# A change to a kernel

A Trainium2 kernel in raw Bass. Each change is traced through the code before it is run; then its result is given, and at the end why.

## The inputs

From the reference program:

~~~python
kernel_name = 'mk_conv_seq_d2_conv_nchw128_6e939a'
~~~

The reference program's inputs, by name, type and shape:

~~~text
x: float32 [4, 128, 64, 64]
L0_conv_ln1_w: float32 [128]
L0_conv_ln1_b: float32 [128]
L0_conv_qkv_w: float32 [384, 128]
L0_conv_proj_w: float32 [128, 128]
L0_conv_proj_b: float32 [128]
L0_conv_ln2_w: float32 [128]
L0_conv_ln2_b: float32 [128]
L0_conv_fc1_w: float32 [256, 128]
L0_conv_fc1_b: float32 [256]
L0_conv_fc2_w: float32 [128, 256]
L0_conv_fc2_b: float32 [128]
L1_conv_conv_w: float32 [128, 128, 3, 3]
L1_conv_conv_b: float32 [128]
L1_conv_gn_w: float32 [128]
L1_conv_gn_b: float32 [128]
L1_conv_in_proj_w: float32 [64, 16]
L1_conv_conv1d_w: float32 [32, 1, 4]
L1_conv_conv1d_b: float32 [32]
L1_conv_x_proj_w: float32 [33, 32]
L1_conv_dt_proj_w: float32 [32, 1]
L1_conv_dt_proj_b: float32 [32]
L1_conv_A_log: float32 [32, 16]
L1_conv_D: float32 [32]
L1_conv_out_proj_w: float32 [16, 32]
~~~

## The kernel

This version passes the check below. Parts that the changes do not touch are left out, as marked.

~~~python
from contextlib import ExitStack
import numpy as np
import concourse.bass as bass
from concourse import mybir
F32 = mybir.dt.float32
F16 = mybir.dt.float16
BF16 = mybir.dt.bfloat16
ALU = mybir.AluOpType
ACT = mybir.ActivationFunctionType
AX = mybir.AxisListType
C = 128
HEADS, HD = 4, 32
SIDE = 64
PAD = SIDE + 2
N = SIDE * SIDE
TC = 512
# ... lines 17 to 23 left out
NB = 8
TILES = 4 * NCH
GROUPS_J = 6
# ... lines 27 to 32 left out
def step_order(u):
    counts = {"R": (3, 2, 2), "first": (1, 1, 1), "last": (3, 2, 0, 3)}
    n = counts["first"][u] if u < 3 else counts["last"][u - 12] if u >= 12 else counts["R"][u % 3]
# ... lines 36 to 41 left out
    before = 2 if n == 3 else 1
# ... lines 43 to 47 left out
RING = ring_order()
# ... lines 49 to 54 left out
def consumed(J, u):
    last = (u + NB) // 3 + 1 if u < NB else GROUPS_J + (u - NB) // 3 + 1
    return J * GROUPS_J + last
START = 1
TWO = 2
L, F, E, ST_N, DCONV = 8, 16, 32, 16, 4
RB = 4
NM = N // TC
SLOTS = 11
FRONT = ("conv", "turn", "x0", "x1", "z0", "z1", "d0", "d1", "c", "u0", "u1")
BACK = ("y0", "y1", "o")
STEPS = range(1, L)
FOLDED = ST_N // 2
# ... lines 68 to 70 left out
WIDTHS = {"mean": 128, "ident": 128, "ones": 32, "wq": 384, "wk": 384, "wv": 128, "proj": 512, "spread": 128, "head_bias": 4,
          "w1": 256, "w2": 256, "vecs": len(VECS), "conv": 9 * 128, "xi": 256, "z": 256, "dt": 128, "bc": 128,
          "out": 64, "D": 128, "group": 128, "A": ST_N, "mask": E}
RAW = {"conv1d": 256, "dt_row": 128}
def build(nc, x_in, consts_in, raw_in, out, B):
    at, pos, raw_at, raw_pos = {}, 0, {}, 0
    for k, width in WIDTHS.items():
        at[k] = pos
# ... lines 79 to 82 left out
    with ExitStack() as ctx:
        sb = lambda name, shape, dt=F32: ctx.enter_context(nc.sbuf_tensor(name, shape, dt))
        sems = lambda names: [ctx.enter_context(nc.semaphore("s_" + name)) for name in names.split()]
# ... lines 86 to 88 left out
        expA = sb("expA", [128, ST_N])
        negA = sb("negA", [128, ST_N, E])
# ... lines 91 to 114 left out
        chi, clo = take([128], F16)[0:4, :], take([128], F16)[0:4, :]
        pcur = take([128])[0:96, :]
        used[0] = at_p
        xc, sq, rstd, z, xln = (take([2, TC]) for _ in range(5))
        lnv = take([TC])
        at_final = used[0]
        used[0] = 0
        xln2, hid = take([N]), take([4, TC])
        xc2, sq2, rstd2 = (take([NCH, TC]) for _ in range(3))
        used[0] = 0
        H = take([SLOTS, RB * ST_N * E])
        xcT, us, dtT = (take([2, L * 128]) for _ in range(3))
        sz = take([4, L * 128])
        dpos, mdt = take([L * 128]), take([L * 128])
        uT, yc, yT = dpos, mdt[:, 0:TC], mdt[:, TC:2 * TC]
        csb = take([2, L * RB * ST_N])
        ucb = take([2, 2 * 128])
        ymc, ymT = take([L * 128]), take([L * 128])
        prod, cb = take([2, RB * ST_N]), take([2 * RB])
        gs, gsums = take([8]), take([NM])
        used[0] = 0
        raw = take([raw_pos])
        used[0] = at_final
        fin = take([N])
        xr = x
        ps = ctx.enter_context(nc.psum_tensor("ps", [128, 8, TC], F32))
        w = lambda k: cst[:, at[k]:at[k] + WIDTHS[k]]
        vec = lambda k: cst[:, at["vecs"] + VECS.index(k):at["vecs"] + VECS.index(k) + 1]
        s_cst, s_raw, s_x0, s_x, s_out = sems("cst raw x0 x out")
        s_prep, s_fill = sems("prep fill")
        s_mean, s_xc, s_sq, s_var, s_ln, s_rstd, s_z, s_xln = sems("mean xc sq var ln rstd z xln")
        s_qk, s_q1, s_q2, s_v, s_v1 = sems("qk q1 q2 v v1")
        s_sm, s_red, s_cneg, s_ct, s_chi, s_clo, s_cdma = sems("sm red cneg ct chi clo cdma")
        s_st, s_p32, s_pair, s_acc, s_pv, s_oev = sems("st p32 pair acc pv oev")
        s_lns, s_rcp, s_bc, s_on, s_pcur, s_proj = sems("lns rcp bc on pcur proj")
        s_fc1, s_gelu, s_fc2, s_x2 = sems("fc1 gelu fc2 x2")
        s_fw, s_fr, s_bw, s_br = sems("fw fr bw br")
# ... lines 152 to 157 stand in the diff
        ST, OB = 0, 6
        RB3 = (4, 5, 7)
        FC1, FC2 = 2, 6
        MEAN4, VAR4 = 0, 4
        YB, BB = 4, 5
        BANK = {"conv": 6, "turn": 7, "x0": 6, "x1": 7, "z0": 6, "z1": 7, "d0": 6, "d1": 7, "c": 6, "y0": 7,
                "u0": 6, "u1": 7, "y1": 6, "o": 7}
        GB = 7
        block = ctx.enter_context(nc.Block())
        ds = bass.ds
        def front_read(M, what):
            return TWO + M * len(FRONT) + FRONT.index(what) + 1
        def back_read(M, what):
# ... lines 171 to 176 stand in the diff
            return H[:, slot(t, par), 1024 * pair:1024 * pair + 1024]
        def rows_n_e(ap):
            return ap.rearrange("p (r n e) -> p r n e", r=2, n=ST_N)
        def decay(pair):
            return ps[:, 2 * pair:2 * pair + 2, :].rearrange("p a b -> p (a b)")
        def over_e(ap, t, pair):
            ap = ap[:, 64 * t + 32 * pair:64 * t + 32 * pair + 32].rearrange("p (r n) -> p r n", r=2)
            return ap.unsqueeze(3).broadcast_to([128, 2, ST_N, E])
        def over_n(ap, t, pair):
            ap = ap[:, 128 * t + 64 * pair:128 * t + 64 * pair + 64].rearrange("p (r e) -> p r e", r=2)
            return ap.unsqueeze(2).broadcast_to([128, 2, ST_N, E])
        def ends(ap):
            return ap.rearrange("p (t x) -> p t x", t=L)[:, 0:L:L - 1, :]
        def v_psum():
            return ps[:, VB, :].rearrange("p (k h d) -> p k h d", k=4, h=HEADS)
        def v_rows(i):
            v = vst[:, :].rearrange("p (h k m) -> p k h m", h=HEADS, k=KB)
            return v[:, ds(i * 4, 4), :, :]
        def v_block(h, k):
            return vst[:, (h * KB + k) * HD:(h * KB + k) * HD + HD]
        def head_base(j):
            return (j & (NJ - NCH)) * TC
        def chunks(eng, body):
            with eng.Fori(0, NCH // 2 - 1) as t:
                body(2 * t, 0, True)
                body(2 * t + 1, 1, True)
            body(NCH - 2, 0, True)
            body(NCH - 1, 1, False)
        def mblocks(eng, body):
            body(0, 0, True, False)
            with eng.Fori(0, (NM - 2) // 2) as t:
                body(2 * t + 1, 1, False, False)
                body(2 * t + 2, 0, False, False)
            body(NM - 1, 1, False, True)
        def qchunks(eng, body):
            body(0, True, True, True)
            with eng.Fori(0, NJ - 3) as t:
# ... lines 214 to 229 left out
        def _(pe):
# ... lines 231 to 247 left out
            pe.sem_inc(s_pv, GROUPS_J)
            for q in (s_proj, s_fc2):
                pe.sem_inc(q, START)
            pe.sem_inc(s_sum, 3)
            pe.sem_inc(s_bw, len(BACK))
            pe.sem_inc(s_fc2, TWO - START)
            with pe.Fori(0, B) as b:
# ... lines 255 to 258 left out
                def qkv(i, par, more):
# ... lines 260 to 269 left out
                    for t in range(4):
                        mm = nc.tensor.matmul(ps[:, VB, 128 * t:128 * t + 128], xln[:, par, 128 * t:128 * t + 128],
                                              w("wv"), start=True, stop=True)
                    mm.then_inc(s_v, 1)
                chunks(pe, qkv)
                def max_tile(j, m, head, bank, free):
                    pe.wait_ge(s_red, free)
                    nc.tensor.matmul(ps[:, bank, :], qst[0:96, ds(j * TC + m // NCH * 128, 128)],
                                     kst[0:96, ds(head + m % NCH * TC, TC)],
                                     start=True, stop=True).then_inc(s_sm, 1)
                def scores(j, u, head):
# ... lines 281 to 284 left out
                    for t in range(2):
                        mm = nc.tensor.matmul(ps[:, ST + 2 * (u % 2) + t, :],
                                              kst[0:98, ds(head + (2 * u + t) * 128, 128)],
                                              qst[0:98, ds(j * TC, TC)], start=True, stop=True)
                    mm.then_inc(s_st, 1)
                def pv_round(j, h, r):
# ... lines 291 to 301 left out
                    mm = nc.tensor.matmul(ps[96:128, OB, :], w("ones"), acc[:, g % 2, TC * (r % 2):TC * (r % 2) + TC],
                                          start=(r == 0), stop=tail)
                    if r % 2 == 1 or tail:
                        mm.then_inc(s_pv, 1)
                def turn_max(J, bank, free):
                    pe.wait_ge(s_cneg, J + 1)
                    pe.wait_ge(s_red, free)
                    nc.tensor.transpose(ps[0:4, bank, 0:128], cneg[:, :], w("ident")).then_inc(s_ct, 1)
                def spread_sums(J, bank, free):
                    pe.wait_ge(s_rcp, J + 1)
                    pe.wait_ge(s_red, free)
                    nc.tensor.matmul(ps[0:96, bank, :], w("spread")[96:128, 0:96], rcp[96:128, :],
                                     start=True, stop=True).then_inc(s_bc, 1)
                def out_project(J, bank, free):
# ... lines 316 to 318 left out
                    nc.tensor.matmul(ps[:, bank, :], pcur[:, :], onrm[:, :],
# ... lines 320 to 325 left out
                for m in range(TILES):
                    at = TILES + 2 + m
                    max_tile(1, m, 0, RB3[at % 3], b * RING_IMAGE + at + 1)
# ... lines 329 to 383 left out
                def mlp(i, par, more):
# ... lines 385 to 389 left out
                    for n in range(2):
                        mm = nc.tensor.matmul(ps[:, FC2, :], w("w2")[:, 128 * n:128 * n + 128],
                                              hid[:, 2 * par + n, :], start=(n == 0), stop=(n == 1))
                    mm.then_inc(s_fc2, 1)
                chunks(pe, mlp)
                M0 = b * NM
                def conv(S, lo, hi):
                    M = M0 + S
# ... lines 398 to 400 left out
                    for n in range(lo, hi):
                        rows = x2[:, ds(8 * S + n // 3, 8), n % 3:n % 3 + SIDE]
                        mm = nc.tensor.matmul(ps[:, BANK["conv"], :].rearrange("p (r w) -> p r w", r=8),
                                              w("conv")[:, 128 * n:128 * n + 128], rows,
                                              start=(n == 0), stop=(n == 8))
                    if hi == 9:
                        mm.then_inc(s_fw, 1)
                def turn(S):
                    M = M0 + S
                    pe.wait_ge(s_fr, front_read(M, "conv"))
                    pe.wait_ge(s_br, back_read(M - 3, "o"))
                    for r in range(RB):
                        mm = nc.tensor.transpose(ps[:, BANK["turn"], 128 * r:128 * r + 128],
                                                 yc[:, 128 * r:128 * r + 128], w("ident"))
                    mm.then_inc(s_fw, 1)
                def xi_half(S, n):
                    pe.wait_ge(s_fr, front_read(M0 + S, "turn"))
                    for t in range(4 * n, 4 * n + 4):
                        for r in range(RB):
                            mm = nc.tensor.matmul(ps[32 * r:32 * r + 32, BANK[f"x{n}"], 128 * (t % 4):128 * (t % 4) + 128],
                                                  w("xi")[:, 32 * t:32 * t + 32], yT[:, 128 * r:128 * r + 128],
                                                  start=True, stop=True)
                    mm.then_inc(s_fw, 1)
                def z_pair(S, n):
                    pe.wait_ge(s_fr, front_read(M0 + S, f"x{n}"))
                    for r in range(2):
                        rows = ps[:, BANK[f"z{n}"], :].rearrange("p (t r e) -> p t r e", t=L, r=2)[:, :, r, :]
                        mm = nc.tensor.matmul(rows, yT[:, 256 * n + 128 * r:256 * n + 128 * r + 128],
                                              w("z").rearrange("p (t e) -> p t e", t=L), start=True, stop=True)
                    mm.then_inc(s_fw, 1)
                def dt_half(S, par, n):
                    pe.wait_ge(s_fr, front_read(M0 + S, f"z{n}"))
                    nc.tensor.matmul(ps[:, BANK[f"d{n}"], :], w("dt"), xcT[:, par, TC * n:TC * n + TC],
                                     start=True, stop=True).then_inc(s_fw, 1)
                def bc_columns(S, par, bank, lo):
                    some = w("bc").rearrange("p (r k) -> p r k", r=RB)[:, :, lo:lo + ST_N]
                    for t in range(L):
                        mm = nc.tensor.matmul(ps[:, bank, 64 * t:64 * t + 64].rearrange("p (r n) -> p r n", r=RB),
                                              xcT[:, par, 128 * t:128 * t + 128], some, start=True, stop=True)
                    return mm
                def c_columns(S, par):
                    pe.wait_ge(s_fr, front_read(M0 + S, "d0"))
                    bc_columns(S, par, BANK["c"], ST_N).then_inc(s_fw, 1)
                def b_columns(S, par):
                    pe.wait_ge(s_dbx, START + (M0 + S) * 14)
                    bc_columns(S, par, BB, 0).then_inc(s_b, 1)
                def turn_u(S, n):
                    M = M0 + S
                    if n == 0:
                        pe.wait_ge(s_u, M + 1)
                        pe.wait_ge(s_fr, front_read(M, "c"))
                    else:
                        pe.wait_ge(s_br, back_read(M - 2, "y0"))
                    for t in range(4):
                        at = TC * n + 128 * t
                        mm = nc.tensor.transpose(ps[:, BANK[f"u{n}"], 128 * t:128 * t + 128], uT[:, at:at + 128], w("ident"))
                    mm.then_inc(s_fw, 1)
                def decay_rates(S, par, t):
                    M = M0 + S
                    if t == 1:
                        pe.wait_ge(s_dt, START + M + 1)
                        pe.wait_ge(s_mul, START + M * 14)
                    else:
                        pe.wait_ge(s_add, M * 12 + 2 * (t - 1))
                    for r in range(RB):
                        mm = nc.tensor.matmul(ps[:, r, :], dtT[32 * r:32 * r + 32, par, 128 * t:128 * t + 128],
                                              negA[32 * r:32 * r + 32, :, :].rearrange("p n e -> p (n e)"),
# ... lines 468 to 484 stand in the diff
                    if lo == 0:
                        pe.wait_ge(s_fold, 7 * M + (7 if 7 in ts else 3))
                    runs = [(slot(ts[0], par), ts)]
                    if len(ts) == 4 and par:
                        runs = [(slot(4, par), ts[:2]), (slot(6, par), ts[2:])]
                    for n in range(lo, hi):
                        for at, some in runs:
                            k = len(some)
                            of = H[:, at:at + k, :].rearrange("p s (q n e) -> p s q n e", q=RB, n=ST_N)[:, :, :, n, :]
                            to = ps[:, YB, 128 * (some[0] % 4):128 * (some[0] % 4) + 128 * k]
                            mm = nc.tensor.matmul(to.rearrange("p (s q e) -> p s q e", s=k, q=RB), w("ident"), of,
                                                  start=False,
                                                  stop=(n == FOLDED - 1 and ts != (2, 3) and some is runs[-1][1]))
                    if hi == FOLDED:
                        mm.then_inc(s_sum, 1)
                def sum_23(S, par, lo, hi):
                    sum_states(S, (2, 3), par, lo, hi)
                def sum_1(S, par):
# ... lines 503 to 508 stand in the diff
                    if has_front:
                        pe.wait_ge(s_fr, front_read(M + 2, "u0" if n else "d1"))
                    pe.wait_ge(s_br, back_read(M - 1, "o"))
                    for t in range(4):
                        at = TC * n + 128 * t
                        mm = nc.tensor.transpose(ps[:, BANK[f"y{n}"], 128 * t:128 * t + 128], ymc[:, at:at + 128], w("ident"))
                    mm.then_inc(s_bw, 1)
                def out_project(S, has_front):
                    M = M0 + S
                    pe.wait_ge(s_br, back_read(M, "y1"))
                    if has_front:
                        pe.wait_ge(s_fr, front_read(M + 2, "u1"))
                    rows = ps[:, BANK["o"], :].rearrange("p (r t f) -> p r t f", r=RB, t=L)
                    for t in range(L):
                        mm = nc.tensor.matmul(rows[:, :, t, :], ymT[:, 128 * t:128 * t + 128],
                                              w("out").rearrange("p (r f) -> p r f", r=RB), start=True, stop=True)
                    mm.then_inc(s_bw, 1)
                pe.wait_ge(s_x2, START + (b + 1) * NCH)
                conv(0, 0, 9)
                turn(0)
                for n in range(2):
                    xi_half(0, n)
                for n in range(2):
                    z_pair(0, n)
                for n in range(2):
                    dt_half(0, 0, n)
                c_columns(0, 0)
                b_columns(0, 0)
                for n in range(2):
                    turn_u(0, n)
                decay_rates(0, 0, 1)
                def scan_block(S, par, first, last):
                    other = 1 - par
                    decay_rates(S, par, 2)
                    if not last:
                        conv(S + 1, 0, 6)
                    decay_rates(S, par, 3)
                    if not last:
                        conv(S + 1, 6, 9)
                    if not first:
                        direct(S - 1, other, 1)
                        sum_4567(S - 1, other, 0, 1)
                    if not last:
                        turn(S + 1)
                    decay_rates(S, par, 4)
                    if not first:
                        sum_4567(S - 1, other, 1, 2)
                    if not last:
                        for n in range(2):
                            xi_half(S + 1, n)
                        for n in range(2):
                            z_pair(S + 1, n)
                    if not first:
                        sum_4567(S - 1, other, 2, 3)
                    decay_rates(S, par, 5)
                    if not last:
                        for n in range(2):
                            dt_half(S + 1, other, n)
                    if not first:
                        sum_4567(S - 1, other, 3, FOLDED)
                    decay_rates(S, par, 6)
                    if not last:
                        c_columns(S + 1, other)
                    if not first:
                        turn_y(S - 1, 0, not last)
                    direct(S, par, 0)
                    sum_23(S, par, 0, 2)
                    decay_rates(S, par, 7)
                    if not last:
                        for n in range(2):
                            turn_u(S + 1, n)
                        b_columns(S + 1, other)
                        decay_rates(S + 1, other, 1)
                    sum_23(S, par, 2, 4)
                    if not first:
                        turn_y(S - 1, 1, not last)
                    sum_23(S, par, 4, FOLDED)
                    sum_1(S, par)
# ... lines 587 to 595 stand in the diff
                nc.tensor.matmul(ps[:, GB, 0:NM], w("group"), gsums[:, :], start=True, stop=True).then_inc(s_gmm, 1)
                pe.wait_ge(s_gsq, b + 1)
                nc.tensor.matmul(ps[:, GB, 0:1], w("group"), gs[:, 2:3], start=True, stop=True).then_inc(s_gvv, 1)
        @block.scalar
        def _(act):
            def square(par, L):
                act.wait_ge(s_xc, START + L + 1)
                nc.scalar.activation(sq[:, par, :], xc[:, par, :], ACT.Square).then_inc(s_sq, 1)
            def inverse_deviation(par, L):
                act.wait_ge(s_var, L + 1)
                nc.scalar.activation(lnv[:, :], ps[:, VAR, :], ACT.Ln, bias=vec("eps")).then_inc(s_ln, 1)
                act.wait_ge(s_ln, START + L + 1)
                nc.scalar.activation(rstd[:, par, :], lnv[:, :], ACT.Exp, scale=-0.5).then_inc(s_rstd, 1)
            act.wait_ge(s_cst, 16)
            for q in (s_ln, s_oev, s_gelu, s_v1):
                act.sem_inc(q, START)
            act.sem_inc(s_gelu, 2)
            act.sem_inc(s_fr, TWO)
            act.sem_inc(s_br, TWO + 2 * len(BACK))
            nc.scalar.activation(expA[:, :], w("A"), ACT.Exp).then_inc(s_prep, 1)
            act.wait_ge(s_prep, 5)
            with act.Fori(0, B) as b:
                L0 = b * 2 * NCH
                nc.scalar.preload_act_table_set("natural_log_exp_and_others")
                square(0, L0)
                inverse_deviation(0, L0)
                def qkv(i, par, more):
                    L = L0 + i
                    K = (b * NCH + i) * 2 * HEADS
                    if more:
                        square(1 - par, L + 1)
                    for k in range(2 * HEADS):
                        if k == HEADS and more:
                            inverse_deviation(1 - par, L + 1)
                        act.wait_ge(s_qk, K + k + 1)
                        st = qst if k < HEADS else kst
                        h = k % HEADS
                        nc.scalar.activation(st[0:96, ds(i * TC + h * N, TC)], ps[0:96, QK + h, :],
# ... lines 634 to 686 left out
                M0 = b * NM
                def front(S, what):
                    act.wait_ge(s_fw, (M0 + S) * len(FRONT) + FRONT.index(what) + 1)
                    return ps[:, BANK[what], :]
                def conv_rows(S):
                    act.wait_ge(s_dt, START + M0 + S)
# ... lines 693 to 695 left out
                def silus(S, par):
# ... lines 697 to 699 left out
                    if not (isinstance(S, int) and S < 4):
                        act.wait_ge(s_gate, 2 * (M0 + S) - 3)
                    for n in range(2):
                        to = gates_of(S).rearrange("p (t x) -> p t x", t=L)[:, :, 64 * n:64 * n + 64]
                        nc.scalar.activation(to, front(S, f"z{n}").rearrange("p (t x) -> p t x", t=L),
                                             ACT.Silu).then_inc(s_fr, 1)
                    nc.scalar.preload_act_table_set("natural_log_exp_and_others")
                def dt_parts(S):
                    for n in range(2):
                        half = slice(TC * n, TC * n + TC)
                        bank = front(S, f"d{n}")
                        nc.scalar.activation(mdt[:, half], bank, ACT.Abs, bias=vec("dt_b")).then_inc(s_m, 1)
                        nc.scalar.activation(dpos[:, half], bank, ACT.Relu, bias=vec("dt_b")).then_inc(s_fr, 1)
                def soft_dt(S):
                    M = M0 + S
# ... lines 715 to 718 left out
                def c_rows(S, par):
                    act.wait_ge(s_hc, 14 * (M0 + S) + 1)
                    nc.scalar.activation(csb[:, par, :], front(S, "c"), ACT.Copy).then_inc(s_fr, 1)
# ... lines 722 to 724 left out
                def decays(S, t):
                    for pair in range(2):
                        act.wait_ge(s_da, (M0 + S) * 14 + 2 * (t - 1) + pair + 1)
                        nc.scalar.activation(decay(pair), decay(pair), ACT.Exp).then_inc(s_ex, 1)
                def back(S, what):
                    act.wait_ge(s_bw, len(BACK) + (M0 + S) * len(BACK) + BACK.index(what) + 1)
# ... lines 731 to 744 left out
                def scan_block(S, par, first, last):
# ... lines 746 to 748 left out
                    if not last:
# ... lines 750 to 752 left out
                    if not last:
                        silus(S + 1, other)
                    decays(S, 5)
                    if not last:
# ... lines 757 to 759 left out
                    if not last:
# ... lines 761 to 764 left out
                    if not last:
                        u_rows(S + 1, other)
                    if not last:
# ... lines 768 to 772 left out
                gated_rows(NM - 1, 0)
                gated_rows(NM - 1, 1)
                out_rows(NM - 1)
                nc.scalar.preload_act_table_set("natural_log_exp_and_others")
                act.wait_ge(s_br, back_read(M0 + NM - 1, "o"))
# ... lines 778 to 789 left out
        def _(dve):
# ... lines 791 to 794 left out
            def normalise(par, L):
                dve.wait_ge(s_rstd, L + 1)
                nc.vector.tensor_tensor(z[:, par, :], xc[:, par, :], rstd[:, par, :], ALU.mult).then_inc(s_z, 1)
            dve.sem_inc(s_q2, 4)
            dve.sem_inc(s_red, RING_START)
            for q in (s_xc, s_on, s_x2, s_mul, s_dbx):
                dve.sem_inc(q, START)
            dve.sem_inc(s_gate, 3)
# ... lines 803 to 806 left out
            nc.vector.tensor_tensor(w("xi"), w("xi"), r("conv1d"), ALU.mult).then_inc(s_prep, 1)
            nc.vector.tensor_tensor(w("dt"), w("dt"), r("dt_row"), ALU.mult).then_inc(s_prep, 1)
            dve.wait_ge(s_prep, 4)
            nc.vector.tensor_tensor(negA[:, :, :], expA[:, :].unsqueeze(2).broadcast_to([128, ST_N, E]),
                                    w("mask").unsqueeze(1).broadcast_to([128, ST_N, E]), ALU.mult).then_inc(s_prep, 1)
            dve.wait_ge(s_prep, 5)
            with dve.Fori(0, B) as b:
# ... lines 814 to 816 left out
                def qkv(i, par, more):
                    L = L0 + i
# ... lines 819 to 821 left out
                    for k in range(2 * HEADS):
# ... lines 823 to 828 left out
                        nc.vector.scalar_tensor_tensor(out=low, in0=ps[r:r + 32, QK + h, :], scalar=QS, in1=low,
                                                       op0=ALU.mult, op1=ALU.subtract).then_inc(s_q2, 1)
                chunks(dve, qkv)
                def reduce_tile(j, m, bank):
                    T = (b * NJ + j) * TILES + m
                    dve.wait_ge(s_sm, T + 1)
                    nc.vector.tensor_reduce(mx[:, m:m + 1], ps[:, bank, :], AX.X,
# ... lines 836 to 840 left out
                def max_rows(J, bank, first=False):
# ... lines 842 to 844 left out
                    turned = ps[0:4, bank, 0:128]
                    nc.vector.tensor_scalar(chi[:, :], turned, 1.0 / ROW, None, ALU.mult).then_inc(s_chi, 1)
                    dve.wait_ge(s_chi, J + 1)
                    nc.vector.scalar_tensor_tensor(out=clo[:, :], in0=turned, scalar=1.0 / ROW, in1=chi[:, :],
                                                   op0=ALU.mult, op1=ALU.subtract).then_inc(s_clo, 1)
                    dve.wait_ge(s_clo, J + 1)
                    dve.sem_inc(s_red, 2)
                def scale_sums(J, bank):
                    dve.wait_ge(s_bc, J + 1)
                    nc.vector.tensor_tensor(onrm[:, :], osb[0:96, :], ps[0:96, bank, :],
                                            ALU.mult).then_inc(s_on, 1)
                    dve.wait_ge(s_on, START + J + 1)
                    dve.sem_inc(s_red, 1)
                def add_heads(j, J, bank):
                    dve.wait_ge(s_proj, START + J + 1)
                    xs = x[:, ds((j & (NCH - 1)) * TC, TC)]
                    nc.vector.scalar_tensor_tensor(out=xs, in0=ps[:, bank, :], scalar=w("head_bias")[:, ds(j // NCH, 1)], in1=xs,
                                                   op0=ALU.add, op1=ALU.add).then_inc(s_red, 1)
                def not_used(j, real):
                    dve.wait_ge(s_red, RING_START + b * RING_IMAGE + RING_FIRST + j * len(RING) + sum(real))
                    dve.sem_inc(s_red, len(RING) - sum(real))
# ... lines 866 to 872 left out
                def attend(j, first, has_next, has_max):
                    J = b * NJ + j
                    real = ring_real(first, has_next, has_max)
                    bank = lambda what: RB3[RING.index(what) % 3]
# ... lines 877 to 879 left out
                    for u in range(UNITS):
                        for m in step_order(u):
                            if has_max and not isinstance(m, str):
                                reduce_tile(j + 2, m, bank(m))
                        if u == 1 and has_next:
                            max_rows(J + 1, bank("turn"))
                        if u == 8 and not first:
                            scale_sums(J - 1, bank("spread"))
                        if u == 11 and not first:
                            add_heads(j - 1, J - 1, bank("project"))
# ... lines 890 to 895 left out
                dve.sem_inc(s_red, 1)
# ... lines 897 to 903 left out
                for i in range(NCH):
# ... lines 905 to 908 left out
                    nc.vector.tensor_tensor(xc2[:, i, :], xc2[:, i, :], rstd2[:, i, :], ALU.mult).then_inc(s_z, 1)
                def mlp(i, par, more):
                    G = b * NCH + i
                    dve.wait_ge(s_fc2, TWO + G + 1)
                    nc.vector.scalar_tensor_tensor(
# ... lines 914 to 916 left out
                        op0=ALU.add, op1=ALU.add).then_inc(s_x2, 1)
                chunks(dve, mlp)
                M0 = b * NM
                def inputs(S, par, t):
                    M = M0 + S
                    dve.wait_ge(s_b, M + 1)
                    dve.wait_ge(s_fr, front_read(M, "u1" if t >= 4 else "u0"))
                    if t in (2, 3):
                        dve.wait_ge(s_sum, 3 * M + 1)
                    if t == 6:
                        dve.wait_ge(s_sum, 3 * M + 3)
                    for pair in range(2):
                        nc.vector.tensor_tensor(rows_n_e(states(t, par, pair)), over_n(us[:, par, :], t, pair),
                                                over_e(ps[:, BB, :], t, pair), ALU.mult).then_inc(s_dbx, 1)
                def decayed(S, par, t):
                    M = M0 + S
                    for pair in range(2):
                        dve.wait_ge(s_ex, M * 14 + 2 * (t - 1) + pair + 1)
                        if t == 1:
                            dve.wait_ge(s_dbx, START + M * 14 + pair + 1)
                        else:
                            dve.wait_ge(s_add, M * 12 + 2 * (t - 2) + pair + 1)
                        if t == L - 1:
                            dve.wait_ge(s_sum, 3 * M + 3)
                        to = decay(pair) if t < L - 1 else states(t, par, pair)
                        nc.vector.tensor_tensor(to, decay(pair), states(t - 1, par, pair), ALU.mult).then_inc(s_mul, 1)
                def added(S, par, t):
                    M = M0 + S
                    for pair in range(2):
                        dve.wait_ge(s_mul, START + M * 14 + 2 * (t - 1) + pair + 1)
                        dve.wait_ge(s_dbx, START + M * 14 + 2 * t + pair + 1)
                        to = states(t, par, pair)
                        nc.vector.tensor_tensor(to, decay(pair), to, ALU.add).then_inc(s_add, 1)
                def dots(S, par):
                    M = M0 + S
                    dve.wait_ge(s_fr, front_read(M, "c"))
                    nc.vector.tensor_tensor(prod[:, :, :], ends(csb[:, par, :]), ends(ps[:, BB, :]), ALU.mult).then_inc(s_prod, 1)
                    dve.wait_ge(s_prod, M + 1)
# ... lines 955 to 965 stand in the diff
                dots(0, 0)
                def scan_block(S, par, first, last):
                    other = 1 - par
                    for t in STEPS:
                        decayed(S, par, t)
                        if t < L - 1:
                            added(S, par, t)
                        if t < L - 2:
                            inputs(S, par, t + 1)
                        if t == 1 and not first:
                            gate(S - 1, other, 0)
                        if t == 5 and not first:
                            gate(S - 1, other, 1)
                    if not last:
                        inputs(S + 1, other, 0)
# ... lines 981 to 988 stand in the diff
                nc.vector.tensor_scalar(gs[:, 5:6], gs[:, 4:5], vec("gn_w"), None, ALU.mult).then_inc(s_gsc2, 1)
                dve.wait_ge(s_gsc2, b + 1)
                nc.vector.scalar_tensor_tensor(out=gs[:, 6:7], in0=gs[:, 1:2], scalar=gs[:, 5:6], in1=vec("gn_b"),
                                               op0=ALU.mult, op1=ALU.add).then_inc(s_gsc, 1)
                for n in range(4):
                    dve.wait_ge(s_gxp, b * 4 + n + 1)
                    rows = fin[:, 1024 * n:1024 * n + 1024].rearrange("p (r w) -> p r w", r=16)
                    nc.vector.tensor_tensor(rows, rows,
                                            x2[:, 16 * n + 1:16 * n + 17, 1:SIDE + 1], ALU.add).then_inc(s_fin, 1)
        @block.gpsimd
        def _(pool):
            def affine(par, L, norm):
                pool.wait_ge(s_z, L + 1)
                pool.sem_inc(s_seen, 1)
                nc.gpsimd.tensor_scalar(xln[:, par, :], z[:, par, :], vec(f"ln{norm}_w"), vec(f"ln{norm}_b"),
                                        ALU.mult, ALU.add).then_inc(s_xln, 1)
            pool.wait_ge(s_cst, 16)
            pool.sem_inc(s_dt, START)
            pool.sem_inc(s_ucb, START)
            pool.sem_inc(s_hc, 15)
            def ones_of_k():
                nc.gpsimd.memset(kst[96:128, :], ROW).then_inc(s_fill, 1)
            ones_of_k()
            with pool.Fori(0, B) as b:
                L0 = b * 2 * NCH
                pool.wait_ge(s_fill, b + 1)
                affine(0, L0, 1)
                def qkv(i, par, more):
                    if more:
                        affine(1 - par, L0 + i + 1, 1)
                chunks(pool, qkv)
                def weights(j, J):
                    pool.wait_ge(s_proj, START + J)
                    pool.sem_inc(s_seen, 1)
                    nc.gpsimd.tensor_copy(pcur[:, :], w("proj")[0:96, ds((j & (NJ - NCH)) * (128 // NCH), 128)]).then_inc(s_pcur, 1)
                def attend(j, first, has_next, has_max):
                    J = b * NJ + j
                    if not first:
                        weights(j - 1, J - 1)
                    for g in range(GROUPS_J - 1):
# ... lines 1029 to 1031 left out
                        pool.sem_inc(s_seen, 1)
                        nc.gpsimd.tensor_tensor(acc[:, g % 2, :], p32[:, u % NB, :], p32[:, (u + 1) % NB, :],
                                                ALU.add).then_inc(s_pair, 1)
                        pool.wait_ge(s_p32, J * UNITS + u + 3)
                        pool.wait_ge(s_pair, J * (GROUPS_J - 1) + g + 1)
                        nc.gpsimd.tensor_tensor(acc[:, g % 2, :], acc[:, g % 2, :], p32[:, (u + 2) % NB, :],
                                                ALU.add).then_inc(s_acc, 1)
                    pool.wait_ge(s_p32, (J + 1) * UNITS)
                    pool.wait_ge(s_pv, J * GROUPS_J + GROUPS_J + 4)
                    pool.sem_inc(s_seen, 1)
                    nc.gpsimd.tensor_tensor(acc[:, 1, 0:TC], p32[:, (UNITS - 1) % NB, 0:TC],
                                            p32[:, (UNITS - 1) % NB, TC:2 * TC], ALU.add).then_inc(s_acc, 1)
                qchunks(pool, attend)
                weights(NJ - 1, b * NJ + NJ - 1)
                L2 = L0 + NCH
                for i in range(NCH):
                    pool.wait_ge(s_z, L2 + i + 1)
                    pool.sem_inc(s_seen, 1)
                    nc.gpsimd.tensor_scalar(xln2[:, i * TC:i * TC + TC], xc2[:, i, :], vec("ln2_w"), vec("ln2_b"),
                                            ALU.mult, ALU.add).then_inc(s_xln, 1)
                M0 = b * NM
                def dt_u(S, par):
                    M = M0 + S
                    pool.wait_ge(s_l, M + 1)
                    pool.wait_ge(s_fr, front_read(M, "d1"))
                    nc.gpsimd.tensor_tensor(dtT[:, par, :], dpos[:, :], mdt[:, :], ALU.add).then_inc(s_dt, 1)
                    pool.wait_ge(s_dt, START + M + 1)
                    nc.gpsimd.tensor_tensor(uT[:, :], dtT[:, par, :], xcT[:, par, :], ALU.mult).then_inc(s_u, 1)
                def direct(S, par):
                    pool.wait_ge(s_cb, M0 + S + 1)
                    pool.wait_ge(s_fr, front_read(M0 + S, "u1"))
                    nc.gpsimd.tensor_tensor(ucb[:, par, :].rearrange("p (t r e) -> p t r e", t=2, r=RB),
                                            ends(us[:, par, :]).rearrange("p t (r e) -> p t r e", r=RB),
                                            cb[:, :].rearrange("p (t r) -> p t r", t=2).unsqueeze(3).broadcast_to([128, 2, RB, E]),
                                            ALU.mult).then_inc(s_ucb, 1)
                def times_c(S, par, t, pair):
                    pool.wait_ge(s_mul, START + (M0 + S) * 14 + 2 * min(t, L - 2) + pair + 1)
                    of = rows_n_e(states(t, par, pair))
                    nc.gpsimd.tensor_tensor(of, of, over_e(csb[:, par, :], t, pair), ALU.mult).then_inc(s_hc, 1)
                def fold(S, par, t):
                    pool.wait_ge(s_hc, 15 + (M0 + S) * 14 + 2 * t)
                    half = H[:, slot(t, par), :].rearrange("p (q k x) -> p q k x", q=RB, k=2)
                    nc.gpsimd.tensor_tensor(half[:, :, 0, :], half[:, :, 0, :], half[:, :, 1, :], ALU.add).then_inc(s_fold, 1)
# ... lines 1075 to 1086 stand in the diff
                ones_of_k()
        @block.sync
        def _(sp):
            sp.dma_start(cst[:, :], consts_in).then_inc(s_cst, 16)
            sp.dma_start(raw[:, :], raw_in).then_inc(s_raw, 16)
            sp.sem_inc(s_out, START)
            def load(b, n):
                rows = x_in[ds(b, 1), :, 16 * n:16 * n + 16, :] if not isinstance(b, int) else \
                    x_in[b:b + 1, :, 16 * n:16 * n + 16, :]
                sp.dma_start(x[:, 1024 * n:1024 * n + 1024],
                             rows.rearrange("a c h w -> c (a h w)")).then_inc(s_x if n else s_x0, 16)
            for n in range(4):
                load(0, n)
            def send_rows(j, J):
                sp.wait_ge(s_clo, J + 1)
                sp.sem_inc(s_step, 1)
                for n, part in enumerate((chi, clo)):
                    dst = qst[96 + n:97 + n, ds(j * TC, TC)]
                    sp.dma_start(dst, part[:, :]).then_inc(s_cdma, 16)
            def image(b, last):
                send_rows(0, b * NJ)
                with sp.Fori(1, NJ) as j:
                    send_rows(j, b * NJ + j)
                for n in range(4):
                    if not last:
                        sp.wait_ge(s_gxp, 4 * b + n + 1)
                        sp.sem_inc(s_step, 1)
                        load(b + 1, n)
                    sp.wait_ge(s_fin, 4 * b + n + 1)
                    sp.sem_inc(s_step, 1)
                    sp.dma_start(out[ds(b, 1), :, 16 * n:16 * n + 16, :].rearrange("a c h w -> c (a h w)"),
                                 fin[:, 1024 * n:1024 * n + 1024]).then_inc(s_out, 16)
            if B > 1:
                with sp.Fori(0, B - 1) as b:
                    image(b, False)
            image(B - 1, True)
            sp.wait_ge(s_out, START + B * 64)
def layout(inp):
# ... lines 1125 to 1128 left out
    parts["ident"] = np.eye(128, dtype=np.float32)
# ... lines 1130 to 1144 left out
    M = lambda k: g["L1_conv_" + k]
    parts["conv"] = M("conv_w").transpose(1, 2, 3, 0).reshape(C, 9 * C)
    in_w = M("in_proj_w")
    xi, taps, gate = (np.zeros((L, F, L, E), np.float32) for _ in range(3))
    for t in range(L):
        gate[t, :, t, :] = in_w[E:].T
# ... lines 1151 to 1154 left out
    parts["xi"], parts["z"] = xi.reshape(128, 256), gate.reshape(128, 256)
    x_w = M("x_proj_w")
    dt_col, dt_row, bc, o_w = (np.zeros((4, E, 4, n), np.float32) for n in (E, E, 2 * ST_N, F))
# ... lines 1158 to 1188 left out
~~~

## The check

Each version is built for the chip and then run in the instruction-level simulator with its race detector on. The run must end, and the outputs must be finite and agree with the reference within bounds. A version can fail by a data race, a semaphore race, a deadlock, NaN or inf, wrong values, a read of memory that it has not written, or a refusal by the build. The simulator fills memory that was never written with NaN and refuses most reads of bytes that still belong to an earlier tile. The race detector takes semaphore waits and drains, with what follows from them, as order. Queue order serves between TensorE's matmuls and transposes, except in the row-tile case below; on another engine it does not order a compute instruction's write after an earlier compute instruction's read, whatever the distance. It also counts as data races, when nothing orders them, two engines on one PSUM bank and 32-partition quadrant, reads included; two matmuls from different row tiles of one tiling mode into one bank and quadrant; and two Pool instructions in which different Q7 cores both read or both write the same 16 partitions, the cores being counted from each operand's start partition. A wait on an engine's compute instruction covers its earlier compute instructions. Most reads of SBUF or PSUM bytes last written under another tensor's name are refused, padding included.

## Change 1, to the kernel above

~~~diff
--- before.py
+++ after.py
@@ -152,6 +152,7 @@
         s_m, s_e, s_l, s_dt, s_u, s_b = sems("m e l dt u b")
         s_da, s_ex, s_mul, s_add, s_dbx, s_hc, s_fold, s_sum = sems("da ex mul add dbx hc fold sum")
         s_prod, s_cb, s_ucb, s_gate = sems("prod cb ucb gate")
+        s_hc7, s_fold7 = sems("hc7 fold7")
         s_gmm, s_gmu, s_gsq, s_gvv, s_gln, s_grs, s_gsc2, s_gsc, s_gxp, s_fin = sems("gmm gmu gsq gvv gln grs gsc2 gsc gxp fin")
         s_seen, s_step = sems("seen step")
         MEAN, VAR, QK, VB = 0, 1, 2, 6
@@ -171,6 +172,8 @@
             return TWO + (M + 2) * len(BACK) + BACK.index(what) + 1
         def slot(t, par):
             return {1: 8, 4: 9, 5: 10}[t] if par and t in (1, 4, 5) else t
+        def y_bank(half, last):
+            return BB if half and last else YB
         def gates_of(S):
             return sz.rearrange("p a b -> p (a b)")[:, ds((S & 3) * (L * 128), L * 128)]
         def states(t, par, pair):
@@ -468,17 +471,21 @@
                                               start=True, stop=True)
                         if r % 2 == 1:
                             mm.then_inc(s_da, 1)
-                def direct(S, par, half):
-                    M = M0 + S
-                    pe.wait_ge(s_gate, 3 + 2 * M + half)
+                def direct(S, par, half, last=False):
+                    M = M0 + S
+                    bank = y_bank(half, last)
+                    if bank == YB:
+                        pe.wait_ge(s_gate, 3 + 2 * M + half)
+                    else:
+                        pe.wait_ge(s_dbx, START + M * 14 + 14)
                     if half == 0:
                         pe.wait_ge(s_ucb, START + M + 1)
                     for t in range(4):
-                        nc.tensor.matmul(ps[:, YB, 128 * t:128 * t + 128],
+                        nc.tensor.matmul(ps[:, bank, 128 * t:128 * t + 128],
                                          xcT[:, par, TC * half + 128 * t:TC * half + 128 * t + 128], w("D"),
                                          start=(t == 0), stop=False)
                     at = 384 if half else 0
-                    nc.tensor.matmul(ps[:, YB, at:at + 128], w("ident"), ucb[:, par, 128 * half:128 * half + 128],
+                    nc.tensor.matmul(ps[:, bank, at:at + 128], w("ident"), ucb[:, par, 128 * half:128 * half + 128],
                                      start=False, stop=False)
                 def sum_states(S, ts, par, lo, hi):
                     M = M0 + S
@@ -503,6 +510,19 @@
                     sum_states(S, (1,), par, 0, FOLDED)
                 def sum_4567(S, par, lo, hi):
                     sum_states(S, (4, 5, 6, 7), par, lo, hi)
+                def sum_last(S, par, t):
+                    M = M0 + S
+                    if t < L - 1:
+                        pe.wait_ge(s_fold, 7 * M + t)
+                    else:
+                        pe.wait_ge(s_fold7, b + 1)
+                    of = H[:, slot(t, par), :].rearrange("p (q n e) -> p q n e", q=RB, n=ST_N)
+                    to = ps[:, y_bank(1, True), 128 * (t % 4):128 * (t % 4) + 128].rearrange("p (q e) -> p q e", q=RB)
+                    for n in range(FOLDED):
+                        mm = nc.tensor.matmul(to, w("ident"), of[:, :, n, :], start=False,
+                                              stop=(t == L - 1 and n == FOLDED - 1))
+                    if t == L - 1:
+                        mm.then_inc(s_sum, 1)
                 def turn_y(S, n, has_front):
                     M = M0 + S
                     pe.wait_ge(s_gate, 3 + 2 * M + n + 1)
@@ -587,9 +607,12 @@
                     if not first:
                         out_project(S - 1, not last)
                 mblocks(pe, scan_block)
-                direct(NM - 1, 1, 1)
+                direct(NM - 1, 1, 1, True)
+                for t in (4, 5):
+                    sum_last(NM - 1, 1, t)
                 turn_y(NM - 1, 0, False)
-                sum_4567(NM - 1, 1, 0, FOLDED)
+                for t in (6, 7):
+                    sum_last(NM - 1, 1, t)
                 turn_y(NM - 1, 1, False)
                 out_project(NM - 1, False)
                 pe.wait_ge(s_br, back_read(M0 + NM - 1, "o"))
@@ -955,11 +978,19 @@
                     dve.wait_ge(s_ucb, START + M)
                     nc.vector.tensor_reduce(cb[:, :], prod[:, :, :].rearrange("p t (r n) -> p (t r) n", n=ST_N), AX.X,
                                             ALU.add).then_inc(s_cb, 1)
-                def gate(S, par, n):
+                def times_c_last(S, par, pair):
+                    dve.wait_ge(s_mul, START + (M0 + S) * 14 + 2 * (L - 2) + pair + 1)
+                    of = rows_n_e(states(L - 1, par, pair))
+                    nc.vector.tensor_tensor(of, of, over_e(csb[:, par, :], L - 1, pair), ALU.mult).then_inc(s_hc7, 1)
+                def fold_last(par):
+                    dve.wait_ge(s_hc7, 2 * b + 2)
+                    half = H[:, slot(L - 1, par), :].rearrange("p (q k x) -> p q k x", q=RB, k=2)
+                    nc.vector.tensor_tensor(half[:, :, 0, :], half[:, :, 0, :], half[:, :, 1, :], ALU.add).then_inc(s_fold7, 1)
+                def gate(S, par, n, last=False):
                     M = M0 + S
                     dve.wait_ge(s_sum, 3 * M + 5 + n)
                     dve.wait_ge(s_bw, len(BACK) * M + n + 1)
-                    nc.vector.tensor_tensor(ymc[:, TC * n:TC * n + TC], ps[:, YB, :], gates_of(S)[:, TC * n:TC * n + TC],
+                    nc.vector.tensor_tensor(ymc[:, TC * n:TC * n + TC], ps[:, y_bank(n, last), :], gates_of(S)[:, TC * n:TC * n + TC],
                                             ALU.mult).then_inc(s_gate, 1)
                 inputs(0, 0, 0)
                 inputs(0, 0, 1)
@@ -981,8 +1012,11 @@
                         inputs(S + 1, other, 1)
                         dots(S + 1, other)
                 mblocks(dve, scan_block)
+                for pair in range(2):
+                    times_c_last(NM - 1, 1, pair)
+                fold_last(1)
                 gate(NM - 1, 1, 0)
-                gate(NM - 1, 1, 1)
+                gate(NM - 1, 1, 1, True)
                 dve.wait_ge(s_gmm, b + 1)
                 nc.vector.tensor_reduce(gs[:, 1:2], ps[:, GB, 0:NM], AX.X, ALU.add, negate=True).then_inc(s_gmu, 1)
                 dve.wait_ge(s_grs, b + 1)
@@ -1075,12 +1109,16 @@
                 dt_u(0, 0)
                 def scan_block(S, par, first, last):
                     direct(S, par)
-                    for t in STEPS:
+                    for t in STEPS[:-1] if last else STEPS:
                         times_c(S, par, t, 0)
                         times_c(S, par, t, 1)
                         if t == 4 and not last:
                             dt_u(S + 1, 1 - par)
                         fold(S, par, t)
+                    if last:
+                        pool.wait_ge(s_fold7, b + 1)
+                        pool.sem_inc(s_hc, 2)
+                        pool.sem_inc(s_fold, 1)
                 mblocks(pool, scan_block)
                 pool.wait_ge(s_sum, 3 + (M0 + NM) * 3)
                 pool.sem_inc(s_seen, 1)
~~~

### Trace

1. Hunks in order.
- Semaphores `s_hc7`, `s_fold7` are added.
- `y_bank` gives BB=5 for half 1 of the last block, else YB=4.
- `direct` gains `last`, with its own bank and an `s_dbx` wait.
- `sum_last` is new on PE: one t at a time, waiting on `s_fold` or `s_fold7`.
- The PE tail after `mblocks` is reordered.
- DVE gains `times_c_last` and `fold_last`; `gate` takes a bank.
- The DVE tail calls them before the gates.
- Pool leaves out t=7 in the last block, then waits on `s_fold7` and adds 2 to `s_hc` and 1 to `s_fold`.

2. Does the new `s_dbx` wait cover every reader of bank 5? `inputs` runs for t=0..6, two increments each, so 14 per block after START. `pe.wait_ge(s_dbx, START + M * 14 + 14)` is therefore the last `inputs(S, par, 6)`. `dots` is earlier on DVE, so it is covered. The last block runs no `b_columns(S + 1, other)`. DVE next touches bank 5 in `gate(..., 1, True)`, behind `s_sum`. Bank 5 has one user at a time.

3. Are the `has_written` bits right in bank 5? `start=(t == 0)` clears the whole 2 KiB bank over the four quadrants. Columns 128..511 are then overwritten by t=1..3, and `ucb` is added at 384. `sum_last` adds at 128*(t%4) = 0, 128, 256, 384 for t=4..7, all with `start=False`. The sums are the same terms as before. Slots for par 1 are 9, 10, 6, 7, as in `slot`.

4. `s_sum` and `s_gate` counts. With M=7, b=0, before the tail: 3+21, plus `sum_23` and `sum_1`, gives 26 = 3M+5, which lets gate 0 pass. `sum_last` at t=7 gives 27 = 3M+6, which gate 1 wants. `turn_y(…,0)` wants `s_gate` 3+14+1, and `turn_y(…,1)` wants one more. Gate 0 waits for nothing issued after `turn_y` 0, so no cycle appears there. The dropped gate wait in `direct` protected YB alone, and bank 4 is no longer written.

5. DVE additions. `times_c_last` waits `START + 14M + 12 + pair + 1`, the `decayed` write of t=7. It reads slot 7 and `csb` par 1, both in SBUF and starting at partition 0, so the operands are legal. `fold_last` waits `2 * b + 2`, both products of this image. `csb` was filled before `dots`, which waited `front_read(M, "c")`. Its par 1 buffer is rewritten at M=9 of the next image behind `s_hc` >= 127 = 15+14*8, which needs Pool's two late increments after `s_fold7`. That reuse is closed.

6. Could Pool's `s_hc` addition meet a wait too early? Before it, `fold(S, par, 6)` waits `15 + 14M + 12`, meaning all twelve products of this block. Once the Pool sequencer is past that standalone wait, no product is outstanding. `pool.sem_inc(s_hc, 2)` takes the count to 15+14(M+1) with no rival increment.

7. The same question for `s_fold`. With b=0, M=7, base 49: folds 1..5 bring 54. The wait on the t=6 products also covers fold 5, which stands earlier on Pool. Fold 6 is then issued and adds the 55th on completion. Next in program come `pool.wait_ge(s_fold7, b + 1)`, `pool.sem_inc(s_hc, 2)`, `pool.sem_inc(s_fold, 1)`. Nothing waits for fold 6 itself.

8. Does `s_fold7` imply fold 6? It comes from DVE `fold_last`, whose chain is `s_hc7`, `times_c_last`, `s_mul` of t=7. None of these waits on `s_fold` or on Pool's `s_hc`. Pool's `times_c(6, pair)` waits on that same `s_mul` value through `min(t, L - 2)`. Both engines therefore start from one event: DVE does two products and a half-size fold, Pool does the same for t=6. By the Trainium skill's "GPSIMD Engine Reference", a two-input elementwise operation takes about twice as long on Pool. DVE may well be done while fold 6 is still running.

9. Does a bare `sem_inc` wait for the engine? The Trainium skill's "PSUM — Partial Sum Buffer" says that a sequencer-only increment waits for earlier instructions to be dispatched, not to complete. The kernel's other late additions fit that: `dve.wait_ge(s_clo, J + 1)` stands directly before `dve.sem_inc(s_red, 2)`, and `dve.wait_ge(s_on, START + J + 1)` before `dve.sem_inc(s_red, 1)`. The new one has a wait only on another engine's semaphore.

10. Who waits on the disputed value? `sum_last(NM - 1, 1, 6)` has `pe.wait_ge(s_fold, 7 * M + t)` = 55. It can be met by fold 6 or by the bare increment, with fold 6 supplying 56 afterwards. In the second order PE reads slot 6, columns with n < 8, while Pool writes `half[:, :, 0, :]` there. Does an earlier PE wait prevent it? t=4 and t=5 wait for 53 and 54, and `turn_y(…, 0)` waits for gate 0, which DVE issues after `fold_last`; none names fold 6. Nothing closes this one: two unordered increments meet one wait, with a data race behind it.

11. Remaining places. `sum_last` at t=7 waits `s_fold7` >= b+1, with a single producer. Pool later waits `s_sum` at 3+(M0+NM)*3 = 27, reached after `sum_last` 7. That wait stands after the bare increment and cannot order it. In the next image the first fold waits are 56+3, by which time fold 6 has completed.

12. Weighing. Banks, counts, bits and operands hold, and no deadlock was found. The fault is the Pool `s_fold` addition unordered with fold 6's own increment, against PE's wait for 7M+6. It should appear as a semaphore race, with the data race on slot 6 as its consequence. The doubt is whether the check counts a bare Pool increment as following that engine's earlier instructions. The forecast is failure by a semaphore race.

Verdict before the run: it fails with a semaphore race (chance of passing: 27 in 100).

### Result

The version failed with a semaphore race.

~~~text
SemaphoreRace: PE (I-4875) waits for semaphore $159 s_fold >= 55, which can be met by Pool (I-9463) (incremented it to 55) and also by Pool (I-9466) (incremented it to 56): on hardware the wait may pass after either.
~~~

## Trying a fix

Step 10 found this. I-9463 is the t=6 `fold` (55) and I-9466 the bare `pool.sem_inc(s_fold, 1)` (56), against PE's `s_fold` >= 55. The repair needs a Pool wait for fold 6's own increment, 7M+6, before the bare one.

~~~diff
--- before.py
+++ after.py
@@ -1118,4 +1118,5 @@
                     if last:
                         pool.wait_ge(s_fold7, b + 1)
+                        pool.wait_ge(s_fold, 7 * (M0 + S) + 6)
                         pool.sem_inc(s_hc, 2)
                         pool.sem_inc(s_fold, 1)
~~~

With M=7 the new wait is for 55, which only folds up to t=6 can supply, since the bare increment stands behind it. PE's wait for 55 then counts fold 6, and the rival comes after it. No deadlock is added: fold 6 waits only for products of t up to 6. The `s_hc` addition already follows fold 6's wait for 15+14M+12. The remaining risk is a second fault that the first hid, in bank 5 or the DVE products; the trace's counts make that unlikely. Chance of passing: 88 in 100.

The patched version passed the check.

The run confirms that the added wait removes the semaphore race and that the check finds no second fault behind it; the patched version was not run on a chip. The patch cures the fault and keeps all of the change. It orders slightly more than the fault needs: the addition to `s_hc` now also waits for fold 6 to complete. The wait directly before `pool.sem_inc(s_fold, 1)` would spare that (not run).

## Why change 1 failed

The rule comes from the message, which lets the wait pass after either increment, and from the PSUM page of the Trainium skill: a sequencer-only increment waits for dispatch, not completion. Before the change all seven `s_fold` increments of a block came from folds, each made on completion in Pool's order. A chip can be harmed too (not run): PE could read slot 6 while Pool still writes `half[:, :, 0, :]`.

The trace in hindsight. The forecast was right. Step 10 decided it, built on steps 7 to 9. The result settles the doubt in step 12: the check does not count a bare Pool increment as following fold 6. Step 6 rests on fold 6's wait for 15+14M+12; the pass does not test it alone, since the new wait also stands before the `s_hc` addition. Step 8's timing estimate was not needed.

To carry over. When a bare `sem_inc` replaces an instruction's own increment, check, for each wait that does not count it, that it is ordered after the increments which that wait counts, or after the wait itself. A wait by the same engine for its earlier increments gives the first order; a wait on another engine's semaphore helps only if its chain shows those increments made (for example through a later compute instruction's increment of the engine that made them) or the wait in question passed.
